# A change to a kernel

A Trainium2 kernel in Tile for eight cores. Each change is traced through the code before it is run; then its result is given, and at the end why.

## The inputs

From the reference program:

~~~python
kernel_name = 'mk_prb_d2_jaxref_r4_c83c49'
~~~

The reference program's inputs, by name, type and shape, before any split over the cores:

~~~text
L0_attn_x: bfloat16 [4, 2048, 256]
L0_attn_Wa: bfloat16 [256, 256]
L0_attn_Wx: bfloat16 [256, 256]
L0_attn_ba: bfloat16 [256]
L0_attn_bx: bfloat16 [256]
L0_attn_Lam: bfloat16 [256]
L0_ffn_Wq: bfloat16 [256, 1024]
L0_ffn_bq: bfloat16 [1024]
L0_ffn_Wk: bfloat16 [256, 1024]
L0_ffn_bk: bfloat16 [1024]
L0_ffn_Wv: bfloat16 [256, 1024]
L0_ffn_bv: bfloat16 [1024]
L0_ffn_Wr: bfloat16 [256, 16]
L0_ffn_br: bfloat16 [16]
L0_ffn_Wo: bfloat16 [256, 256]
L0_ffn_bo: bfloat16 [256]
L1_attn_W_q: bfloat16 [256, 256]
L1_attn_b_q: bfloat16 [256]
L1_attn_W_k: bfloat16 [256, 256]
L1_attn_b_k: bfloat16 [256]
L1_attn_W_v: bfloat16 [256, 256]
L1_attn_b_v: bfloat16 [256]
L1_attn_W_o: bfloat16 [256, 256]
L1_attn_b_o: bfloat16 [256]
L1_ffn_W_r: bfloat16 [256, 256]
L1_ffn_W_k: bfloat16 [256, 256]
L1_ffn_W_v: bfloat16 [256, 256]
L1_ffn_mu_r: bfloat16 [256]
L1_ffn_mu_k: bfloat16 [256]
~~~

## The kernel

This version passes the check below. Parts that the changes do not touch are left out, as marked.

~~~python
import math
from contextlib import ExitStack
import numpy as np
from concourse import bass, mybir
from concourse.masks import make_identity
F32 = mybir.dt.float32
BF = mybir.dt.bfloat16
I32 = mybir.dt.int32
U32 = mybir.dt.uint32
AF = mybir.ActivationFunctionType
OP = mybir.AluOpType
ds = bass.ds
LN8 = math.log(8.0)
def input_shard_spec():
    return {
        "L0_attn_x": (("core_a", "core_b"), None, None),
        "L0_attn_Wa": (None, "hbm"),
        "L0_attn_Wx": (None, "hbm"),
        "L0_attn_ba": ("hbm",),
        "L0_attn_bx": ("hbm",),
        "L0_attn_Lam": ("hbm",),
    }
SUM_MAX = 1e25
N_SUMS = 32 + 128
def kernel(tc, ins, outs):
    nc = tc.nc
    pid = nc.partition_id()
    masks = mask_tensors(nc)
    ins = {k: v[tuple(slice(None) for _ in v.shape)] for k, v in ins.items()}
    unsafe = emit(tc, ins, outs[0], pid, masks, False)
    with tc.If(unsafe > 0):
        emit(tc, ins, outs[0], pid, masks, True)
def mask_tensors(nc):
    mask_np = np.zeros((2, 128, 64), np.float32)
    jj_, cc_ = np.meshgrid(np.arange(64), np.arange(64), indexing="ij")
    for p_ in range(2):
        mask_np[p_, :64] = jj_ <= cc_
        mask_np[p_, 64:] = (jj_ <= cc_) if p_ == 1 else (jj_ < cc_)
    me_np = np.zeros((128, 2), np.float32)
    for e_ in range(2):
# ... lines 41 to 51 left out
def emit(tc, ins, out, pid, masks, safe):
    nc = tc.nc
    V, S, G, PE = nc.vector, nc.scalar, nc.gpsimd, nc.tensor
# ... lines 55 to 58 left out
    with ExitStack() as es:
# ... lines 60 to 67 left out
        def psS():
            return s_pool[0].tile([128, 2, 512], F32, name="S", tag="S", bufs=3)
        def psS1():
            return s_pool[0].tile([128, 3, 512], F32, name="S1", tag="S1", bufs=2)
        def tileP():
            if s_pool[1]:
                return s_pool[2].tile([128, 3, 512], BF, name="P1", tag="P1", bufs=2 if safe else 6)
            return s_pool[2].tile([128, 2, 512], BF, name="P", tag="P", bufs=5 if safe else 9)
        def switch_spool():
            s_es.close()
            s_pool[1] = 1
            s_pool[0] = s_es.enter_context(tc.psum_pool(name="psS1", bufs=2, reuse_waits="tile"))
            s_pool[2] = s_es.enter_context(tc.sbuf_pool(name="pP1", bufs=1, reuse_waits="tile"))
        def psA():
            return pp.tile([128, 512], F32, name="acc", tag="acc", bufs=1)
        def psM(shape=(128, 512), dt=F32):
            return pp.tile(list(shape), dt, name="m", tag="m", bufs=1)
        ET = mybir.EngineType
# ... lines 86 to 88 left out
        PB = 7
        x_all = ap_.tile([128, 2, 8, 256], BF, name="x_all")
# ... lines 91 to 94 left out
        identf = cp.tile([128, 128], F32, name="identf")
        make_identity(nc, identf[:])
        ident = cp.tile([128, 128], BF, name="ident")
        V.tensor_copy(ident[:], identf[:])
        epad = cp.tile([128, 384], BF, name="epad")
        G.memset(epad[:], 0.0)
        G.tensor_copy(epad[:, 128:256], identf[:])
        ones = cp.tile([128, 128], BF, name="ones")
        G.memset(ones[:], 1.0)
        onesf = cp.tile([128, 128], F32, name="onesf")
        G.memset(onesf[:], 1.0)
        quarter = cp.tile([128, 1], F32, name="quarter")
        G.memset(quarter[:], 0.25)
        wz = wp.tile([128, 512], BF, name="wz", tag="ts0", bufs=2)
# ... lines 109 to 112 left out
        eps = cp.tile([128, 1], F32, name="eps")
        G.memset(eps[:], 1e-5)
        rsum = cp.tile([128, N_SUMS], F32, name="rsum")
        dum = cp.tile([128, 1], F32, name="dum")
        S.activation(dum[:], eps[:], AF.Sqrt)
        hl8 = cp.tile([128, 1], F32, name="hl8")
        G.memset(hl8[:], -0.5 * LN8)
        def load(eng, name, shape, src, dt=BF):
            t = cp.tile(shape, dt, name="c_" + name)
            eng.dma_start(out=t[:], in_=src)
            return t
        k2 = lambda a: a.rearrange("(k p) n -> p k n", p=128)
        row = lambda a: a.rearrange("(o n) -> o n", o=1)
        col2 = lambda a: a.rearrange("(k p) -> p k", p=128)
        Wa = load(nc.sync, "Wa", [128, 2, 128], k2(ins["L0_attn_Wa"][:, :]))
        Wx = load(nc.sync, "Wx", [128, 2, 128], k2(ins["L0_attn_Wx"][:, :]))
        rgc = cp.tile([128, 3], BF, name="rgc")
# ... lines 130 to 133 left out
        Wqkv = ap_.tile([128, 3, 2, 1024], BF, name="Wqkv", tag="ev")
# ... lines 135 to 140 left out
        b3 = ap_.tile([1, 3, 1024], BF, name="b3", tag="t6")
# ... lines 142 to 152 left out
        c1b = cp.tile([128, 5, 2], BF, name="c1b")
# ... lines 154 to 160 left out
        def newton_rstd(var, n):
            v = wp.tile([128, n], F32, name="nr_v", tag="nr_v%d" % n)
            G.tensor_scalar(v[:], var, 1e-5, None, OP.add)
            ti = wp.tile([128, n], I32, name="nr_t", tag="nr_t%d" % n)
            V.tensor_scalar(ti[:], v[:].bitcast(I32), 1, None, OP.logical_shift_right)
            y = wp.tile([128, n], F32, name="nr_y", tag="nr_y%d" % n)
            V.tensor_scalar(y[:].bitcast(I32), ti[:], -1.0, 1597463007.0, OP.mult, OP.add)
            G.tensor_scalar(v[:], v[:], -0.5, None, OP.mult)
            a = wp.tile([128, n], F32, name="nr_a", tag="nr_a%d" % n)
# ... lines 170 to 175 left out
        ab = cp.tile([128, 3], F32, name="ab")
        am = cp.tile([128, 1], F32, name="am")
        wrf = cp.tile([128, 2, 16], F32, name="wrf")
        G.tensor_copy(wrf[:], Wr[:])
        G.tensor_scalar(ab[:], rgc[:], 0.5, None, OP.mult)
        xnT = ap_.tile([128, 2, 2, 1024], BF, name="xnT", tag="t_xnT")
        xn = ap_.tile([128, 2, 8, 256], BF, name="xn", tag="t_xn")
        mv = cp.tile([128, 2, 8, 2], F32, name="mv")
        ssq = cp.tile([128, 5, 2], F32, name="ssq")
        junk = wp.tile([128, 256], BF, name="junk", tag="ts2", bufs=3)
# ... lines 186 to 189 left out
        for n in range(8):
            for t in range(2):
                if (t, n) not in on_act:
                    st = wp.tile([128, 6], F32, name="bn", tag="bn", bufs=4)
# ... lines 194 to 196 left out
        m2 = cp.tile([128, 5], F32, name="m2")
# ... lines 198 to 202 left out
        sd = cp.tile([128, 16], F32, name="sd")
        S.activation(sd[:].rearrange("p (t n) -> p t n", t=2), mv[:, :, :, 1], AF.Sqrt, bias=eps[:])
        rs = cp.tile([128, 16], F32, name="rs")
        V.reciprocal(rs[:], sd[:])
        nmr = cp.tile([128, 16], F32, name="nmr")
# ... lines 208 to 211 left out
        for t in range(2):
            for n0 in (0, 4):
                for n in range(n0, n0 + 4):
                    j = t * 8 + n
                    if n in (1, 4, 6):
                        S.activation(xn[:, t, n, :], x_all[:, t, n, :], AF.Identity, bias=nmr[:, j:j + 1],
                                     scale=rs[:, j:j + 1])
                    else:
                        V.tensor_scalar(xn[:, t, n, :], x_all[:, t, n, :], mv[:, t, n, 0:1], rs[:, j:j + 1],
                                        OP.subtract, OP.mult)
        S.activation(am[:], ab[:, 2:3], AF.Tanh)
        for t in range(2):
            for n0 in (0, 4):
                tp = s_pool[0].tile([128, 2, 4, 128], BF, name="tpS", tag="S", bufs=3)
# ... lines 226 to 233 left out
                if n0 == 0:
                    S.copy(dst, tp[:])
                else:
                    V.tensor_copy(dst, tp[:])
        tha = ap_.tile([128, 2, 1024], F32, name="tha", tag="b8a")
        thu = ap_.tile([128, 2, 2, 1024], BF, name="thu", tag="b8d")
        sqbt = ap_.tile([128, 2, 2048], BF, name="sqbt", tag="b8e")
        thx, u = thu[:, 0], thu[:, 1]
        sq, bt = sqbt[:, 0, :], sqbt[:, 1, :]
        atat = ap_.tile([128, 2, 2048], F32, name="atat", tag="b16")
        at, at2 = atat[:, 0, :], atat[:, 1, :]
        def gate(W, o, bi, t):
            ps = psS()
            for h in range(2):
                for k in range(2):
                    PE.matmul(ps[:, h, :], lhsT=W[:, k, :], rhs=xnT[:, k, t, h * 512:(h + 1) * 512],
                              start=(k == 0), stop=(k == 1))
            S.activation(o[:, t, :], ps[:].rearrange("p a b -> p (a b)"), AF.Tanh, bias=ab[:, bi:bi + 1], scale=0.5)
        G.tensor_scalar(am[:], am[:], 0.5, 0.5, OP.mult, OP.add)
        G.tensor_scalar(am[:], am[:], 1.0, None, OP.min)
        xm = cp.tile([128, 2], F32, name="xm")
# ... lines 255 to 258 left out
        rt = cp.tile([1, 64], F32, name="rt")
# ... lines 260 to 263 left out
        idx = cp.tile([1, 8], U32, name="idx")
        V.max_index(idx[:], l8, lg)
        V.tensor_scalar(rt[:, 24:25], l8[:, 0:1], -1.0, None, OP.mult)
        e16 = cp.tile([1, 16], F32, name="e16")
# ... lines 268 to 270 left out
        Wqs = cp.tile([128, 2, 4, 64], BF, name="Wqs")
        Wks = cp.tile([128, 2, 4, 64], BF, name="Wks")
        Wvs = cp.tile([128, 2, 4, 64], BF, name="Wvs")
        bsr = cp.tile([1, 3, 4, 64], BF, name="bsr")
# ... lines 275 to 285 left out
        V.reciprocal(rt[:, 32:33], rt[:, 35:36])
        g = rt[:, 40:44]
        V.tensor_scalar(g, rt[:, 36:40], rt[:, 32:33], None, OP.mult)
        gate(Wa, tha, 0, 0)
        gate(Wa, tha, 0, 1)
        gate(Wx, thx, 1, 0)
        for j in range(2, 4):
            V.tensor_copy(Wqs[:, :, j, :], Wq[:, :, ds(hs[j] * 64, 64)])
            V.tensor_copy(Wks[:, :, j, :], Wk[:, :, ds(hs[j] * 64, 64)])
        g_ps = psM()
        for i in range(3):
            for pr in range(2):
                PE.matmul(g_ps[:, 6 + i * 2 + pr:7 + i * 2 + pr],
                          lhsT=bsr[0:1, i, 2 * pr:2 * pr + 2, :].rearrange("p a b -> p (a b)"),
                          rhs=ones[0:1, 0:1], start=True, stop=True, skip_group_check=True)
        PE.matmul(g_ps[:, 0:4], lhsT=onesf[0:1, 0:128], rhs=g, start=True, stop=True, skip_group_check=True)
        PE.matmul(g_ps[0:64, 4:6], lhsT=onesf[0:1, 0:64], rhs=rt[:, 40:44:2], start=True, stop=True,
                  skip_group_check=True, tile_position=(0, 0))
        PE.matmul(g_ps[64:128, 4:6], lhsT=onesf[0:1, 0:64], rhs=rt[:, 41:44:2], start=True, stop=True,
                  skip_group_check=True, tile_position=(0, 64))
        gb = cp.tile([128, 12], F32, name="gb")
        V.tensor_copy(gb[:], g_ps[:, 0:12])
        gall = gb[:, 0:6]
        bsel = gb[:, 6:12].rearrange("p (a b) -> p a b", a=3)
        g2 = cp.tile([128, 2], F32, name="g2")
        V.scalar_tensor_tensor(g2[:], gall[:, 4:6], 0.125, gall[:, 4:6], OP.mult, OP.mult)
        for j in range(4):
            V.tensor_scalar(Wvs[:, :, j, :], Wv[:, :, ds(hs[j] * 64, 64)], gall[:, j:j + 1], None, OP.mult)
        QT = ap_.tile([128, 2, 1024], BF, name="QT")
        KT = ap_.tile([128, 2, 2048], BF, name="KT")
        V0 = ap_.tile([128, 16, 256], BF, name="V0")
        def projQ(pr, hlist=(0, 1)):
            for h in hlist:
                ps = psM()
                for k in range(2):
                    PE.matmul(ps[:], lhsT=Wqs[:, k, 2 * pr:2 * pr + 2, :].rearrange("p a b -> p (a b)"),
                              rhs=xnT[:, k, ds(par, 1), h * 512:(h + 1) * 512], start=(k == 0), stop=(k == 1))
                V.tensor_scalar(QT[:, pr, h * 512:(h + 1) * 512], ps[:], bsel[:, 0, pr:pr + 1], g2[:, pr:pr + 1],
                                OP.add, OP.mult)
        def projK(pr, q, ps=None):
            ps = psM() if ps is None else ps
            for k in range(2):
                PE.matmul(ps[:], lhsT=Wks[:, k, 2 * pr:2 * pr + 2, :].rearrange("p a b -> p (a b)"),
                          rhs=xnT[:, k, q // 2, (q % 2) * 512:(q % 2 + 1) * 512], start=(k == 0), stop=(k == 1))
            V.tensor_scalar(KT[:, pr, q * 512:(q + 1) * 512], ps[:], bsel[:, 1, pr:pr + 1], None, OP.add)
        def projV(kt0):
            ps = psM((128, 2, 256))
            for q in range(2):
                kt = kt0 + q
                for k in range(2):
                    PE.matmul(ps[:, q, :], lhsT=xnT[:, k, kt // 8, (kt % 8) * 128:(kt % 8 + 1) * 128],
                              rhs=Wvs[:, k, :, :].rearrange("p a b -> p (a b)"), start=(k == 0), stop=(k == 1))
            V.tensor_copy(V0[:, kt0:kt0 + 2, :], ps[:])
        at_tv = at.rearrange("p (i two) -> p two i", two=2)
        u_tv = u.rearrange("p t i -> p (t i)").rearrange("p (i two) -> p two i", two=2)
        def wide(kind, a, t):
            ps = psS()
            if kind == "V":
                pv = ps[:].rearrange("p a (b c) -> p (a b) c", b=2)
                for q in range(4):
                    kt = a + q
                    for k in range(2):
                        PE.matmul(pv[:, q, :], lhsT=xnT[:, k, kt // 8, (kt % 8) * 128:(kt % 8 + 1) * 128],
                                  rhs=Wvs[:, k, :, :].rearrange("p a b -> p (a b)"), start=(k == 0), stop=(k == 1))
                V.tensor_copy(V0[:, a:a + 4, :], pv)
                return
            for h in range(2):
                for k in range(2):
                    PE.matmul(ps[:, h, :], lhsT=Wks[:, k, 2 * a:2 * a + 2, :].rearrange("p a b -> p (a b)"),
                              rhs=xnT[:, k, t, h * 512:(h + 1) * 512], start=(k == 0), stop=(k == 1))
            V.tensor_scalar(KT[:, a, t * 1024:(t + 1) * 1024], ps[:].rearrange("p a b -> p (a b)"),
                            bsel[:, 1, a:a + 1], None, OP.add)
        projQ(0, (0,))
        wide("K", 0, 0)
        gate(Wx, thx, 1, 1)
        S.activation(tha[:], tha[:], AF.Exp, bias=hl8[:], scale=-0.5 * LN8)
        wide("V", 0, 0)
        V.tensor_scalar(at_tv, tha[:], 1.0, am[:], OP.min, OP.mult)
        wide("K", 0, 1)
        for kt in (4, 8, 12):
            wide("V", kt, 0)
        G.tensor_tensor(at2, at, at, OP.mult)
        for t in range(2):
            G.tensor_scalar(thx[:, t, :], thx[:, t, :], 1.0, None, OP.add)
            G.tensor_tensor(u_tv[:, t, :], thx[:, t, :], xnT[:, ds(par, 1), t, :].rearrange("p o i -> p (o i)"),
                            OP.mult)
        yt = ap_.tile([128, 2048], BF, name="yt", tag="t6")
        yown = ap_.tile([128, 1024], BF, name="yown")
        yrec = ap_.tile([128, 1024], BF, name="yrec")
        ytv = yt[:].rearrange("p (i two) -> p two i", two=2)
        RG = [list(range(8))]
        def bcast(ev, mine, rep):
            with tc.collective(replica_groups=RG, shared_outs=[ev], sems=1) as cc:
                (recv,) = cc.sems
                cc.remote_dma_broadcast_einops(ev, mine, remote_sem=recv, repeat=rep)
                cc.wait_inc(recv, 16, acquire=[ev])
        def rg_sqrt():
            S.activation(sq, at2, AF.Sqrt, bias=quarter[:], scale=-0.25)
        def rg_bt(t):
            sl = slice(t * 1024, (t + 1) * 1024)
            V.tensor_tensor(bt[:, sl], sq[:, sl], u.rearrange("p t i -> p (t i)")[:, sl], OP.mult)
        def rg_scan(q):
            sl = slice(q * 512, (q + 1) * 512)
            V.tensor_tensor_scan(yt[:, sl], at[:, sl], bt[:, sl], 0.0 if q == 0 else yt[:, q * 512 - 1:q * 512],
                                 OP.mult, OP.add)
        def rg_send():
            ysend = ap_.tile([128, 1024], BF, name="ysend", tag="b8a")
            V.tensor_copy(ysend[:], ytv[:, ds(1 - par, 1), :].rearrange("p o i -> p (o i)"))
            G.tensor_copy(yown[:], ytv[:, ds(par, 1), :].rearrange("p o i -> p (o i)"))
            yev = ap_.tile([128, 8, 1024], BF, name="yev", tag="ev", bufs=1)
            bcast(yev[:], ysend[:], "R p f -> S p R f")
            G.tensor_copy(yrec[:], yev[:, ds(partner, 1), :].rearrange("p o i -> p (o i)"))
        bvg = cp.tile([128, 2], BF, name="bvg")
        crow = cp.tile([1, 256], BF, name="crow")
        c1 = cp.tile([128, 5, 2], F32, name="c1")
        crow1 = cp.tile([1, 256], BF, name="crow1")
        FT = [cp.tile([128, 2, 256], BF, name="FT%d" % i) for i in range(3)]
        WrT, WkT, WvT = FT
        def prep_rows():
            V.tensor_tensor(bvg[:], bsel[:, 2, :], gall[:, 4:6], OP.mult)
            G.tensor_copy(c1[:], c1b[:])
            ps = psM()
            for pr in range(2):
                PE.matmul(ps[0:1, 0:256], lhsT=bvg[:, pr:pr + 1], rhs=Wo[:, pr, :], start=(pr == 0),
                          stop=(pr == 1), skip_group_check=True)
            for k in range(2):
                PE.matmul(ps[0:1, 256:512], lhsT=c1b[:, 2, k:k + 1], rhs=W1o[:, k, :], start=(k == 0),
                          stop=(k == 1), skip_group_check=True)
            V.tensor_tensor(crow[:], ps[0:1, 0:256], bo[:], OP.add)
            V.tensor_tensor(crow1[:], ps[0:1, 256:512], b1o[:], OP.add)
        def prep_w(wi):
            W, WT = (Fr, Fk, Fv)[wi], FT[wi]
            tp = psM((128, 2, 2, 128), BF)
            for dblk in range(2):
                for cblk in range(2):
                    PE.transpose(tp[:, cblk, dblk, :], W[:, dblk, cblk * 128:(cblk + 1) * 128], ident[:])
            V.tensor_scalar(WT[:].rearrange("p k (d c) -> p k d c", d=2), tp[:], 0.5 if wi == 2 else 1.0, None,
                            OP.mult)
        rexp = []
        for e in range(2):
            r_ = cp.tile([128, 4, 4, 32], BF, name="rexp%d" % e)
            G.memset(r_[:], 0.0)
            rexp.append(r_)
        L = {}
        def pB(i0):
            require("rg")
            require("prep")
            X = psM((128, 2, 256))
            for q_ in range(2):
                i = i0 + q_
                PE.matmul(X[:, q_, :], lhsT=ones[0:1, 0:128], rhs=crow[:], start=True, stop=False)
                PE.matmul(X[:, q_, :], lhsT=yown[:, i * 128:(i + 1) * 128],
                          rhs=epad[:, ds(128 - 128 * par, 256)], start=False, stop=False)
                PE.matmul(X[:, q_, :], lhsT=yrec[:, i * 128:(i + 1) * 128],
                          rhs=epad[:, ds(128 * par, 256)], start=False, stop=True)
            V.tensor_tensor(L["x1"][:, i0:i0 + 2, :], X[:],
                            x_all[:, ds(par, 1), i0:i0 + 2, :].rearrange("p o n c -> p (o n) c"), OP.add)
        def alloc_l1():
            L["x1"] = ap_.tile([128, 8, 256], F32, name="x1", tag="b8d")
            L["xn1T"] = ap_.tile([128, 2, 16, 2, 64], BF, name="xn1T", tag="t_xnT")
            L["ppad"] = ap_.tile([128, 2, 1025], BF, name="ppad", tag="b8e")
            G.memset(L["ppad"][:, :, 0:1], 0.0)
            L["K1T"] = ap_.tile([128, 2, 2048], BF, name="K1T", tag="t_xn")
            L["Q1T"] = ap_.tile([128, 2, 2, 1024], BF, name="Q1T", tag="b8a")
            L["V1"] = ap_.tile([128, 16, 8, 64], BF, name="V1", tag="b16")
            V.memset(L["V1"][:, :, :, 16:48], 0.0)
            V.memset(L["V1"][:, :, :, 16:17], 1.0)
            V.memset(L["V1"][:, :, :, 32:33], 1.0)
        hi, lo, lo1, lo2 = [], [], [], []
        clock = [0.0, 0.0]
        last = {}
        phase = [0]
        queues = (("hi", hi), ("lo", lo), ("lo1", lo1), ("lo2", lo2))
        def bg(lst, delay, fn, tag=None):
            if not lst:
                for nm, q in queues:
                    if q is lst:
                        last[nm] = max(last.get(nm, -1e9), clock[0])
            lst.append((delay, fn, tag))
        def pop(nm, q):
            _, fn, _ = q.pop(0)
            last[nm] = clock[0]
            fn()
        def run_bg(n):
            for _ in range(n):
                for nm, q in queues[:3 + phase[0]]:
                    if q and clock[0] >= last.get(nm, -1e9) + q[0][0]:
                        pop(nm, q)
                        break
        def require(tag):
            for nm, q in queues:
                while any(t[2] == tag for t in q):
                    pop(nm, q)
        def flush(q):
            while q:
                q.pop(0)[1]()
        OnTs = {}
        pend = []
        def drain(k):
            while len(pend) > k:
                pend.pop(0)()
        def minus_rows(mr, nq, nh):
            w = 128 // nh
            pad = wp.tile([128, 4, nh, w], BF, name="pad", tag="pad", bufs=1)
            V.memset(pad[:], 0.0)
            V.tensor_scalar(mr[:], mr[:], -1.0, None, OP.mult)
            V.tensor_copy(pad[:, 0:nq, :, 0], mr[:])
            V.tensor_tensor(pad[:, 0:nq, :, 1], mr[:], pad[:, 0:nq, :, 0], OP.subtract)
            tp = psM((128, 4, 128), BF)
            for qt in range(nq):
                PE.transpose(tp[:, qt, :], pad[:, qt, :, :].rearrange("p a b -> p (a b)"), ident[:])
            nm = wp.tile([128, 512], BF, name="nm", tag="nm", bufs=1)
            V.tensor_copy(nm[:, 0:128 * nq], tp[:, 0:nq, :].rearrange("p a b -> p (a b)"))
            return nm
        def units0(c, pr):
            st = {}
            if pr == 0:
                OnTs[c] = wp.tile([128, 2, 512], BF, name="OnT", tag="OnT")
            OnT = OnTs[c]
            def row_max():
                mx = wp.tile([128, 4, 2, 2], F32, name="mx", tag="mx", bufs=1)
                for qt in range(4):
                    for hh in range(2):
                        for a in range(2):
                            s = psS()
                            q0 = c * 512 + qt * 128
                            for h in range(2):
                                PE.matmul(s[:, h, :], lhsT=QT[64 * hh:64 * hh + 64, pr, q0:q0 + 128],
                                          rhs=KT[64 * hh:64 * hh + 64, pr, (2 * a + h) * 512:(2 * a + h + 1) * 512],
                                          start=True, stop=True, tile_position=(64 * hh, 0))
                            V.tensor_reduce(mx[:, qt, hh, a:a + 1], s[:].rearrange("p a b -> p (a b)"), op=OP.max,
                                            axis=mybir.AxisListType.X)
                mr = wp.tile([128, 4, 2], F32, name="mr", tag="mr", bufs=1)
                V.tensor_tensor(mr[:], mx[:, :, :, 0], mx[:, :, :, 1], OP.max)
                st["nm"] = minus_rows(mr, 4, 2)
            def mk(kt):
                def emS():
                    if kt == 0 and safe:
                        require(("q10", "q2", "prep", "none")[2 * c + pr - 1] if c + pr else "none")
                        row_max()
                    s = psS()
                    for hh in range(2):
                        PE.matmul(s[:, hh, :], lhsT=KT[64 * hh:64 * hh + 64, pr, kt * 128:(kt + 1) * 128],
                                  rhs=QT[64 * hh:64 * hh + 64, pr, c * 512:(c + 1) * 512], start=True, stop=not safe,
                                  tile_position=(64 * hh, 0))
                        if safe:
                            PE.matmul(s[:, hh, :], lhsT=ones[64 * hh:64 * hh + 2, 0:128],
                                      rhs=st["nm"][64 * hh:64 * hh + 2, :], start=False, stop=True,
                                      tile_position=(64 * hh, 0))
                    return s
                def emE(s):
                    P = tileP()
                    S.activation(P[:], s[:], AF.Exp)
                    pend.append(lambda: tree(P))
                    return P
                def tree(P):
                    stack = st.setdefault("stk", [])
                    stack.append(P[:])
                    k = kt + 1
                    for n in range({2: 1, 4: 2, 6: 1, 8: 3, 10: 1, 12: 3, 14: 2, 16: 2}.get(k, 0)):
                        b_, a_ = stack.pop(), stack.pop()
                        lev = min(n, 2)
                        o = wp.tile([128, 2, 512], BF, name="ts%d" % lev, tag="ts%d" % lev, bufs=2 if lev < 2 else 3)
                        (G if n == 0 and k in (4, 8) else V).tensor_tensor(o[:], a_, b_, OP.add)
                        stack.append(o[:])
                    if k == 16:
                        st["T"] = stack[0]
                def emPV(P):
                    if kt == 0:
                        st["O"] = psA()
                    O = st["O"]
                    for hh in range(2):
                        j = 2 * pr + hh
                        PE.matmul(O[64 * hh:64 * hh + 64, :], lhsT=V0[:, kt, j * 64:(j + 1) * 64], rhs=P[:, hh, :],
                                  start=(kt == 0), stop=(kt == 15), skip_group_check=True,
                                  tile_position=(0, 64 * hh))
                    if kt == 12:
                        require(("q10", "q2", "prep", "none")[2 * c + pr])
                    if kt == 15:
                        drain(0)
                        O_sb = wp.tile([128, 512], F32, name="O_sb", tag="O_sb")
                        V.tensor_copy(O_sb[:], O[:])
                        rx = wp.tile([128, 8, 64], BF, name="rx", tag="rx")
                        def n1():
                            T = st["T"]
                            nat = psM()
                            for qt in range(4):
                                for hh in range(2):
                                    PE.matmul(nat[:, qt * 2 + hh:qt * 2 + hh + 1],
                                              lhsT=T[:, hh, qt * 128:(qt + 1) * 128], rhs=ones[:, 0:1], start=True,
                                              stop=True, skip_group_check=True)
                            rn = rsum[:, 16 * c + 8 * pr:16 * c + 8 * pr + 8]
                            V.reciprocal(rn, nat[:, 0:8])
                            V.tensor_copy(rx[:], rn[:, :, None].broadcast_to([128, 8, 64]))
                        def n2():
                            R = psM()
                            for qt in range(4):
                                PE.matmul(R[:, qt * 128:(qt + 1) * 128],
                                          lhsT=rx[:, 2 * qt:2 * qt + 2, :].rearrange("p a b -> p (a b)"),
                                          rhs=ident[:], start=True, stop=True, skip_group_check=True)
                            V.tensor_tensor(OnT[:, pr, :], O_sb[:], R[:], OP.mult)
                            if pr == 1:
                                last["lo"] = clock[0]
                                last["lo1"] = clock[0] + 18000
                                pass
                                post0(c, OnT)
                                if c == 1:
                                    ffn(1)
                        bg(hi, 5400 if pr == 0 else 2600, n1)
                        bg(hi, 1700, n2)
                return emS, emE, emPV, 904
            return [mk(kt) for kt in range(16)]
        own = {}
        def post0(c, OnT):
            q = lo
            vv = wp.tile([128, 4], F32, name="vv1", tag="vv1")
            mv1 = wp.tile([128, 4, 2], F32, name="mv1", tag="mv1")
            own[c] = wp.tile([128, 2, 512], BF, name="xown", tag="xown")
            def pX(n):
                require("rg")
                require(("b", c))
                x1 = L["x1"]
                X = psM((128, 2, 256))
# ... lines 609 to 616 left out
                sts = [wp.tile([128, 6], F32, name="bn", tag="bn", bufs=4) for _ in range(2)]
# ... lines 618 to 621 left out
            def pT():
                rsl.append(newton_rstd(mv1[:, :, 1], 4))
            def pTa():
                rs = rsl[0]
                for n in range(4):
                    i = 4 * c + n
                    xo = wp.tile([128, 256], BF, name="xo", tag="xo", bufs=4)
                    V.tensor_scalar(xo[:], L["x1"][:, i, :], mv1[:, n, 0:1], rs[:, n:n + 1], OP.subtract, OP.mult)
                    xos.append(xo)
            def pT2():
                tp = psM((128, 2, 4, 128), BF)
                for n in range(4):
                    for k in range(2):
                        PE.transpose(tp[:, k, n, :], xos[n][:, k * 128:(k + 1) * 128], ident[:])
                V.tensor_copy(own[c][:].rearrange("p k (n c) -> p k n c", n=4), tp[:])
                ev = ap_.tile([128, 8, 1024], BF, name="xev", tag="ev", bufs=1)
                bcast(ev[:], own[c][:].rearrange("p k i -> p (k i)"), "R p f -> S p R f")
                evs.append(ev)
            def pC():
# ... lines 641 to 648 left out
                for h in range(2):
                    bg(lo1, 0, lambda h=h: pK(1, h), (c, 1))
                for h in range(2):
                    bg(lo1, 0, lambda h=h: pV(8 * c + 4 * h, 1), (c, 1))
            def pQ(m):
                ps = psM()
                for k in range(2):
                    PE.matmul(ps[:], lhsT=W1q[:, k, m * 128:(m + 1) * 128], rhs=own[c][:, k, :], start=(k == 0),
                              stop=(k == 1))
                qb = wp.tile([128, 512], BF, name="qb", tag="qb")
                V.tensor_scalar(qb[:], ps[:], c1[:, 0, m:m + 1], None, OP.add)
                for e in range(2):
                    V.tensor_scalar(L["Q1T"][:, m, e, c * 512:(c + 1) * 512], qb[:], me[:, e:e + 1], None, OP.mult)
            def pK(m, h):
                ps = psM()
                r0 = 8 * c + 4 * h
                for k in range(2):
                    PE.matmul(ps[:], lhsT=W1k[:, k, m * 128:(m + 1) * 128],
                              rhs=L["xn1T"][:, k, r0:r0 + 4, :, :].rearrange("p a b j -> p (a b j)"),
                              start=(k == 0), stop=(k == 1))
                V.tensor_scalar(L["K1T"][:, m, r0 * 128:(r0 + 4) * 128], ps[:], c1[:, 1, m:m + 1], None, OP.add)
            def pV(kt0, m):
                ps = psM((128, 4, 128))
                for q_ in range(4):
                    for k in range(2):
                        PE.matmul(ps[:, q_, :],
                                  lhsT=L["xn1T"][:, k, kt0 + q_, :, :].rearrange("p b j -> p (b j)"),
                                  rhs=W1v[:, k, m * 128:(m + 1) * 128], start=(k == 0), stop=(k == 1))
                psv = ps[:].rearrange("p q (j e d) -> p q j e d", j=4, e=2)
                for e in range(2):
                    V.tensor_copy(L["V1"][:, kt0:kt0 + 4, 4 * m:4 * m + 4, 48 * e:48 * e + 16], psv[:, :, :, e, :])
            xos, rsl, evs = [], [], []
            for n in (0, 2):
                bg(lo, 900 if n == 0 else 0, lambda n=n: pX(n), (c, 0))
            bg(lo, 0, pT, (c, 0))
            bg(lo, 4400, pTa, (c, 0))
            bg(lo, 900, pT2, (c, 0))
            for m in range(2):
                bg(lo, 900, lambda m=m: pQ(m), (c, m))
            bg(lo, 7200, pC, (c, 0))
            if c == 1:
                for h in range(2):
                    bg(lo, 900 if h == 0 else 0, lambda h=h: pK(0, h), (c, 0))
                for h in range(2):
                    bg(lo, 0, lambda h=h: pV(8 * c + 4 * h, 0), (c, 0))
        def wide1():
            require((0, 0))
            ps = psS()
            for h in range(2):
# ... lines 698 to 711 left out
        def ffn(c):
            F = {}
            def f0():
                for nm, tg_ in (("xp", "ts0"), ("df", "ts0"), ("xr", "ts1"), ("xk", "ts1"), ("kk", "ts2")):
                    F[nm] = wp.tile([128, 2, 512], BF, name=nm, tag=tg_, bufs=3 if nm == "kk" else 2)
                xp, df, xr, xk = F["xp"], F["df"], F["xr"], F["xk"]
                G.tensor_copy(xp[:], L["ppad"][:, :, ds(512 * c + par, 512)])
                G.tensor_tensor(df[:], own[c][:], xp[:], OP.subtract)
                for k in range(2):
                    for dst, mu in ((xk, 4), (xr, 3)):
                        G.tensor_scalar(dst[:, k, :], df[:, k, :], c1[:, mu, k:k + 1], None, OP.mult)
                        G.tensor_tensor(dst[:, k, :], dst[:, k, :], xp[:, k, :], OP.add)
            def fk(d):
                xk, kk = F["xk"], F["kk"]
                ps = psM()
                for k in range(2):
                    PE.matmul(ps[:], lhsT=WkT[:, k, d * 128:(d + 1) * 128], rhs=xk[:, k, :], start=(k == 0),
                              stop=(k == 1))
                V.tensor_scalar(kk[:, d, :], ps[:], 0.0, None, OP.max)
                G.tensor_tensor(kk[:, d, :], kk[:, d, :], kk[:, d, :], OP.mult)
            ths = {}
            def fr(n):
                rp = psM((128, 2, 256))
                for q_ in range(2):
                    tk = slice((n + q_) * 128, (n + q_ + 1) * 128)
                    for k in range(2):
                        PE.matmul(rp[:, q_, :], lhsT=F["xr"][:, k, tk], rhs=WrT[:, k, :], start=(k == 0), stop=(k == 1))
                th = wp.tile([128, 2, 256], BF, name="th", tag="th", bufs=1)
                V.tensor_copy(th[:], rp[:])
                ths[n] = th
            def fr2(n):
                th = ths[n]
                S.activation(th[:], th[:], AF.Tanh, scale=0.5)
                ths[n] = th
            def fv(n):
# ... lines 747 to 751 left out
                f = wp.tile([128, 2, 256], F32, name="f", tag="f", bufs=1)
                V.scalar_tensor_tensor(f[:], ths[n][:], 1.0, vp[:], OP.add, OP.mult)
                i = 4 * c + n
                if c == 0:
                    for q_ in range(2):
                        finish(i + q_, f[:, q_, :])
                else:
                    G.tensor_tensor(L["x1"][:, i:i + 2, :], L["x1"][:, i:i + 2, :], f[:], OP.add)
            q = lo2
            tg = ("f", c)
            bg(q, 0, f0, tg)
            bg(q, 15000, lambda: fk(0), tg)
            bg(q, 1200, lambda: fk(1), tg)
            for n in (0, 2):
                bg(q, 1200, lambda n=n: fr(n), tg)
                bg(q, 2600, lambda n=n: fr2(n), tg)
                bg(q, 700, lambda n=n: fv(n), tg)
        CH = [(0, 512), (512, 384), (896, 128)]
        Ons = {}
        def units1(ci, m, e):
# ... lines 772 to 774 left out
            if gi == 0:
                Ons[ci] = wp.tile([128, 4, 512], BF, name="On", tag="On", bufs=1)
# ... lines 777 to 780 left out
            if wc == 512:
                order = full + [dg[i] for p in (6, 5, 4) for i in (p, 6 - p)] + [dg[3]]
            else:
                order = full + dg
            rows, cur, o = [], [], 0
# ... lines 786 to 796 left out
            banks = [(j, b) for b in rows for j in range(4)]
            tot = lambda b: b[1][-1][2] + b[1][-1][3]
            fulls = [b for b in banks if tot(b) == 512]
            part = [b for b in banks if tot(b) < 512]
            groups = [fulls[3 * i:3 * i + 3] for i in range(len(fulls) // 3)]
            rest = fulls[3 * (len(fulls) // 3):]
            if rest:
                groups.append(rest + ([part.pop(0)] if part else []))
            while part:
                groups.append(part[:3])
# ... lines 807 to 810 left out
            def row_max():
                nq = wc // 128
                mx = wp.tile([128, 4, 4, 4], F32, name="mx1", tag="mx1", bufs=1)
# ... lines 814 to 827 left out
                mr = wp.tile([128, 4, 4], F32, name="mr1", tag="mr1", bufs=1)
                V.tensor_reduce(mr[:], mx[:], op=OP.max, axis=mybir.AxisListType.X)
                st["nm"] = minus_rows(mr, 4, 4)
            def mk(ui, gr):
                def view(t):
                    ws = [tot(b) for b in gr]
                    if all(w == ws[0] for w in ws):
                        return t[:, 0:len(gr), 0:ws[0]]
                    return t[:].rearrange("p a b -> p (a b)")[:, 0:sum(ws)]
                def emS():
                    if ui == 0:
                        require((min(ci, 1), m))
                        if safe:
                            row_max()
# ... lines 842 to 855 left out
                                              skip_group_check=True, tile_position=(32 * j, 0))
                    if safe:
                        V.tensor_scalar(view(s), view(s), 80.0, None, OP.min)
                    return s
                def emE(s):
                    P = tileP()
                    S.activation(view(P), view(s), AF.Exp)
                    bi = 0
                    while bi < len(gr):
                        sp = gr[bi][1]
                        be = bi
                        while be < len(gr) and gr[be][1] == sp:
                            be += 1
                        for kt, a, o, w in sp:
                            d0 = 64 * kt - q0c
                            if d0 < 0 or a >= d0 + 64:
                                continue
                            mo = a - d0
                            mw = min(64 - mo, w)
                            v = P[:, bi:be, o:o + mw]
                            V.tensor_tensor(v, v, maskb[:, None, mo:mo + mw].broadcast_to([128, be - bi, mw]),
                                            OP.mult)
                        bi = be
                    return P
                def emPV(P):
                    if ui == 0:
                        st["O"] = psA()
                    O = st["O"]
                    mx = max(len(b[1]) for b in gr)
                    for si in range(mx):
                        for bi, (j, sp) in enumerate(gr):
                            if si < len(sp):
                                kt, a, o, w = sp[si]
                                st["n"] += 1
                                PE.matmul(O[32 * j:32 * j + 32, a:a + w],
                                          lhsT=V1[:, kt, 4 * m + j, 32 * e:32 * e + 32], rhs=P[:, bi, o:o + w],
                                          start=(j not in seen), stop=(st["n"] > npv - 4), skip_group_check=True,
                                          tile_position=(0, 32 * j))
                                seen.add(j)
                    if ui == len(groups) - 1:
                        norm1(ci, m, e, O, On)
                cols = sum(tot(b) for b in gr)
                return emS, emE, emPV, cols * 0.833 + 51
            return [mk(ui, gr) for ui, gr in enumerate(groups)]
        def sums_ok():
            ge = wp.tile([128, N_SUMS], F32, name="ge", tag="ge", bufs=1)
            V.tensor_scalar(ge[:], rsum[:], 1.0 / SUM_MAX, None, OP.is_ge)
            good = wp.tile([128, 1], F32, name="good", tag="good", bufs=1)
            V.scalar_tensor_tensor(ge[:], rsum[:], SUM_MAX, ge[:], OP.is_le, OP.mult, accum_out=good[:])
            goodb = wp.tile([128, 1], BF, name="goodb", tag="goodb", bufs=1)
            V.tensor_copy(goodb[:], good[:])
            tot = psM()
            PE.matmul(tot[:, 0:1], lhsT=ones[:], rhs=goodb[:], start=True, stop=True)
            bad = wp.tile([128, 1], F32, name="bad", tag="bad", bufs=1)
            V.tensor_scalar(bad[:], tot[:, 0:1], 128.0 * N_SUMS, None, OP.is_lt)
            flag["mine"] = bad
        flag = {}
        def finish(i, addend):
            last_one = i == 7 and not safe
            wide_ = 258 if last_one else 256
            ob = wp.tile([128, 258], BF, name="ob", tag="ob", bufs=4)
            V.tensor_tensor(ob[:, 0:256], addend, L["x1"][:, i, :], OP.add)
            if last_one:
                V.tensor_copy(ob[:, 256:258], flag["mine"][:].broadcast_to([128, 2]))
            ev = ap_.tile([128, 8 * 258], BF, name="oev", tag="oev", bufs=2)
            ev = ev[:, 0:8 * wide_].rearrange("p (r f) -> p r f", r=8)
            bcast(ev, ob[:, 0:wide_], "R p f -> S p R f")
            if last_one:
                fl = wp.tile([1, 1], F32, name="fl", tag="fl", bufs=1)
                V.tensor_reduce(fl[:], ev[0:1, :, 256], op=OP.max, axis=mybir.AxisListType.X)
                fi = wp.tile([1, 1], I32, name="fi", tag="fi", bufs=1)
                V.tensor_copy(fi[:], fl[:])
                flag["all"] = fi
                for t, eng in enumerate((nc.sync, S)):
                    eng.dma_start(out=ov[i][:, :, 256 * t:256 * t + 256], in_=ev[:, t:8:2, 0:256])
            else:
                nc.sync.dma_start(out=ov[i], in_=ev.rearrange("p (b t) f -> p b (t f)", b=4))
        def norm1(ci, m, e, O, On):
            q0c, wc = CH[ci]
            nq = wc // 128
            gi = 2 * m + e
            O_sb = wp.tile([128, 512], BF, name="O_sb", tag="O_sb1")
            V.tensor_copy(O_sb[:, 0:wc], O[:, 0:wc])
            x1 = L["x1"]
            def n1():
                nat = psM()
                for qt in range(nq):
                    PE.matmul(nat[:, qt * 4:qt * 4 + 4], lhsT=O_sb[:, qt * 128:(qt + 1) * 128],
                              rhs=ident[:, 16 * (1 - e):128:32], start=True, stop=True, skip_group_check=True)
                r0 = 32 + 16 * (q0c // 128) + 4 * nq * gi
                rn = rsum[:, r0:r0 + 4 * nq].rearrange("p (a b) -> p a b", b=4)
                V.reciprocal(rn, nat[:, 0:4 * nq].rearrange("p (a b) -> p a b", b=4))
                V.tensor_copy(rexp[e][:, 0:nq, :, 16 * e:16 * e + 16],
                              rn[:, :, :, None].broadcast_to([128, nq, 4, 16]))
                if ci == 2 and gi == 3 and not safe:
                    sums_ok()
            def n2():
                R = psM()
                for qt in range(nq):
                    PE.matmul(R[:, qt * 128:(qt + 1) * 128],
                              lhsT=rexp[e][:, qt, :, :].rearrange("p a b -> p (a b)"), rhs=ident[:],
                              start=True, stop=True, skip_group_check=True)
                V.tensor_tensor(On[:, gi, 0:wc], O_sb[:, 0:wc], R[:, 0:wc], OP.mult)
            def pj(n, w):
                if n == 0 and ci > 0:
                    require(("f", 1))
                gs = range(4) if ci == 0 else (range(3) if gi == 2 else (3,))
                X = psM((128, 2, 256))
                for q_ in range(w):
                    tk = slice((n + q_) * 128, (n + q_ + 1) * 128)
                    for a, g_ in enumerate(gs):
                        PE.matmul(X[:, q_, :], lhsT=On[:, g_, tk], rhs=W1o[:, g_ // 2, :], start=(a == 0),
                                  stop=(ci > 0 and gi == 3))
                    if ci == 0 or gi == 2:
                        PE.matmul(X[:, q_, :], lhsT=ones[0:1, 0:128], rhs=crow1[:], start=False, stop=True)
                i = q0c // 128 + n
                if gi == 2 or ci == 0:
                    V.tensor_tensor(x1[:, i:i + w, :], X[:, 0:w, :], x1[:, i:i + w, :], OP.add)
                else:
                    for q_ in range(w):
                        finish(i + q_, X[:, q_, :])
            bg(hi, 1200, n1)
            bg(hi, 1200, n2)
            if gi >= (2 if ci else 3):
                for n in range(0, nq, 2):
                    bg(hi, 1200 if n == 0 else 0, lambda n=n: pj(n, min(2, nq - n)))
                if ci == 0 and gi == 3:
                    phase[0] = 1
                    bg(hi, 0, lambda: (ffn(0), last.__setitem__("lo2", clock[0])))
        ov = out[:, :, :].flatten().rearrange("(b i p f) -> i p b f", b=4, i=8, p=128, f=512)
        bg(lo, 0, lambda: projQ(1, (0,)), "q10")
        for q_ in range(4):
            bg(lo, 0, lambda q_=q_: projK(1, q_), "q10")
        bg(lo, 0, lambda: projQ(0, (1,)), "q2")
        bg(lo, 0, lambda: projQ(1, (1,)), "q2")
        bg(lo, 0, prep_rows, "prep")
        for wi in range(3):
            bg(lo, 0, lambda wi=wi: prep_w(wi), "prep")
        bg(hi, 6500, rg_sqrt, "rg")
        for t in range(2):
            bg(hi, 1800, lambda t=t: rg_bt(t), "rg")
        for q_ in range(4):
            bg(hi, 1000, lambda q_=q_: rg_scan(q_), "rg")
        bg(hi, 0, rg_send, "rg")
        bg(hi, 1800, alloc_l1, "rg")
        for i0 in (0, 2, 4, 6):
            bg(lo, 0, lambda i0=i0: pB(i0), ("b", i0 // 4))
        last["hi"] = 0.0
        U0 = []
        for c in range(2):
            for pr in range(2):
                U0 += units0(c, pr)
        if safe:
            def run_all():
                while any(q for _, q in queues):
                    nm, q = next((nm, q) for nm, q in queues if q)
                    pop(nm, q)
            def one(un):
                P = un[1](un[0]())
                drain(0)
                un[2](P)
                run_all()
            for un in U0:
                one(un)
            wide1()
            switch_spool()
            for ci in range(len(CH)):
                for m in range(2):
                    for e in range(2):
                        for un in units1(ci, m, e):
                            one(un)
            return None
        Ss, Pq = {}, {}
        n0 = len(U0)
        for i in range(3):
            Ss[i] = U0[i][0]()
        U1 = []
        S1 = {}
        for p in range(n0 // 2):
            for i in (2 * p, 2 * p + 1):
                Pq[i] = U0[i][1](Ss.pop(i))
                clock[0] += U0[i][3]
            for i in (2 * p + 3, 2 * p + 4):
                if i < n0:
                    Ss[i] = U0[i][0]()
            if 2 * p + 4 == n0:
                wide1()
            if 2 * p + 2 == n0:
                switch_spool()
                for m in range(2):
                    for e in range(2):
                        U1 += units1(0, m, e)
                for i in range(2):
                    S1[i] = U1[i][0]()
            run_bg(1)
            drain(3)
            for i in (2 * p, 2 * p + 1):
                U0[i][2](Pq.pop(i))
            run_bg(1)
            drain(2 if 2 * p + 2 < n0 else 0)
        i = 0
        nch = 1
        Pq1 = {}
        while i < len(U1):
            Pc = U1[i][1](S1.pop(i))
            clock[0] += U1[i][3]
            if i + 2 >= len(U1) and nch < len(CH):
                for m in range(2):
                    for e in range(2):
                        U1 += units1(nch, m, e)
                nch += 1
            if i + 2 < len(U1):
                S1[i + 2] = U1[i + 2][0]()
            Pq1[i] = Pc
            if i >= 1:
                U1[i - 1][2](Pq1.pop(i - 1))
            run_bg(1)
            i += 1
        U1[-1][2](Pq1.pop(len(U1) - 1))
        assert not lo and not lo2
        while hi or lo:
            flush(hi)
        ms.close()
        return nc.values_load(flag["all"][0:1, 0:1], min_val=0, max_val=1)
~~~

## The check

Each version is built for the chip and then run in the instruction-level simulator with its race detector on. The run must end, and the outputs must be finite and agree with the reference within bounds. A version can fail by a data race, a semaphore race, a deadlock, NaN or inf, wrong values, a read of memory that it has not written, or a refusal by the build. The simulator fills memory that was never written with NaN and refuses most reads of bytes that still belong to an earlier tile. Tile gives a tile its slot at its first write; tiles of one tag take their slots in the order in which the code first writes them, while other ready work may be reordered; a deadlock over slots is found when the kernel is built. The race detector takes semaphore waits and drains, with what follows from them, as order. Queue order serves between TensorE's matmuls and transposes, except in the row-tile case below; on another engine it does not order a compute instruction's write after an earlier compute instruction's read, whatever the distance. It also counts as data races, when nothing orders them, two engines on one PSUM bank and 32-partition quadrant, reads included; two matmuls from different row tiles of one tiling mode into one bank and quadrant; and two Pool instructions in which different Q7 cores both read or both write the same 16 partitions, the cores being counted from each operand's start partition. A wait on an engine's compute instruction covers its earlier compute instructions. Most reads of SBUF or PSUM bytes last written under another tensor's name are refused, padding included.

## Change 1, to the kernel above

~~~diff
--- before.py
+++ after.py
@@ -441,6 +441,7 @@
             V.tensor_tensor(L["x1"][:, i0:i0 + 2, :], X[:],
                             x_all[:, ds(par, 1), i0:i0 + 2, :].rearrange("p o n c -> p (o n) c"), OP.add)
         def alloc_l1():
+            last["lo"] = clock[0]
             L["x1"] = ap_.tile([128, 8, 256], F32, name="x1", tag="b8d")
             L["xn1T"] = ap_.tile([128, 2, 16, 2, 64], BF, name="xn1T", tag="t_xnT")
             L["ppad"] = ap_.tile([128, 2, 1025], BF, name="ppad", tag="b8e")
@@ -999,7 +1000,7 @@
         bg(hi, 0, rg_send, "rg")
         bg(hi, 1800, alloc_l1, "rg")
         for i0 in (0, 2, 4, 6):
-            bg(lo, 0, lambda i0=i0: pB(i0), ("b", i0 // 4))
+            bg(lo, 9000 if i0 == 0 else 0, lambda i0=i0: pB(i0), ("b", i0 // 4))
         last["hi"] = 0.0
         U0 = []
         for c in range(2):
~~~

### Trace

1. Hunk 1 adds `last["lo"] = clock[0]` at the head of `alloc_l1`, a Python-side timestamp touching no chip instruction. Hunk 2 changes the delay of the `pB(0)` entry in `lo` from 0 to 9000; the tags `("b", 0)`, `("b", 1)` and the list order stay. Only emission order can change: `pB` uses psum tag "m", `x1` (tag "b8d"), `yown`, `yrec`, `x_all`.

2. Name check: `last` and `clock` are defined after `alloc_l1`, but it runs only when popped. `last` is mutated by item, so no local shadows it. Closed.

3. The clock gains 2*904 = 1808 per pair p, with two `run_bg(1)` per p.
 - p=0 to 2 pop six `lo` entries.
 - p=3 (7232): `rg_sqrt`, then the last "q2".
 - p=4 (9040 >= 9032): `rg_bt(0)`, `prep_rows`.
 - p=5: `rg_bt(1)`, `prep_w(0)`. p=6: `rg_scan(0)`, `prep_w(1)`.
 - p=7 (14464): `rg_scan(1)`, `prep_w(2)`, so `last["lo"]`=14464. Unit 15 appends n1 (5400) and n2 (1700) to `hi`.

4. Before, at p=8 (16272) the second `run_bg` popped `pB(0)`, whose `require("rg")` pulled scan 3, `rg_send` and `alloc_l1` forward. After: `pB` needs 23464, so p=8 emits only scan 2; p=9 (18080) scan 3 and `rg_send`; p=10 (19888 >= 19880) `alloc_l1`, setting `last["lo"]`=19888. `pB(0)` is now due at 28888. The "rg" entries keep their mutual order, so `ysend` before `Q1T` on "b8a" and the other tag successions of these entries are unchanged.

5. Side effect: n1 of unit 15 is due 5400 after `alloc_l1`, at 25288, hence p=13 (25312) instead of p=11 (21696); n2 falls at p=14. Does this hurt `st["T"]`? The tree at k=16 does two adds, so T lies in tag "ts1" with 2 buffers. The next group's k=4 takes the other slot and k=8 (unit 23) needs T's slot. `pend` keeps two trees, so tree(23) is written at the end of p=12, now before n1's reads of T. Previously n1 came first.

6. Is that a cycle? The k=8 `V.tensor_tensor` into "ts1" waits for the `nat` matmuls. These need T (written at unit 15), `ones` and the "m" slot, whose previous holder is `prep_w(2)`'s `tp`, consumed at p=7. None depends on tree(23).
 - Even with PE in code order, ahead of `nat` stand PV(24), PV(25) and S matmuls for units 29, 30. They need exp(26) and exp(27).
 - Those exps need P slots of units 17 and 18 (9 buffers), whose trees and PVs are complete without k=8.
 - Thus `nat` runs, T is released, and the add proceeds. The cost is a stall. T is a distinct tile until release, so its data is not overwritten.

7. Other tiles held by the later n1/n2: the `O_sb` of unit 15 is read by n2 at p=14, and the next `O_sb` is written at unit 31, p=15. `rx` is next written by n1 at p=17. The "m" order is nat, R, then X of `pB`: each is consumed by its own V instruction, so one buffer suffices.

8. `pB` trips: p=15 (28928 >= 28888) emits `pB(0)`, then `pB(2)`; p=16 emits `pB(4)`, `pB(6)`. Unit 31 appends n1 to an empty `hi` at 28928; n1 pops at p=17 (32544), n2 at p=18 (34352). There `post0(0)` runs with `lo` empty, as before. Its `pX` still has `require(("b", c))`, and all four `pB` precede it in `lo` anyway. `x1` is written before it is read.

9. Does `wide1` at p=30 still find its data? `post0(0)` registered tags `(0, 0)` at p=18, and `require((0, 0))` pops them. Parts of `wide1` and `post0` are left out, but their queue state from p=18 is unchanged, so `assert not lo and not lo2` sees the same state as before.

10. Safe variant: `run_all` and `require` ignore delays and `hi` drains first, so `alloc_l1` still precedes `pB`; the order is identical. Collectives keep the same order on every core because `clock` is compile-time. No engine, operand, bank or size changes. Cross-engine order still comes from the dependencies of each tile; the Trainium skill requires PSUM to be guarded by bank and quadrant, and "m" accesses remain chained by tile.

11. Weighing: the riskiest new access is tree(23)'s write into T's "ts1" slot ahead of n1 in the code. It closes on `nat = psM()` with `lhsT=T[...]`, whose inputs are all ready independently. Neither a cycle nor an unwritten read follows, so the forecast is a pass; a builder objection to the inverted slot order is the residue.

Verdict before the run: it passes the check (chance of passing: 86 in 100).

### Result

The version passed the check.

## Why change 1 passed

A near version deadlocked:

~~~text
concourse.bass_interp.DeadlockException: Deadlock detected!
Tile ts1_932 (needed by I-933, InstTensorTensor from kernel.py::548) is waiting for a slot of tag 'ts1' (without tag= or offset=, a tile's tag is its name) of pool 'work' (bufs=2); all of that tag's slots are held by ts1_818, ts1_898.
Tile P_1007 (needed by I-1008, InstActivation from kernel.py::537) is waiting for a slot of tag 'P' (without tag= or offset=, a tile's tag is its name) of pool 'pP0' (bufs=9); all of that tag's slots are held by P_1005, P_916, P_918, P_936, P_938, P_952, P_954, P_972, P_974.
[cut]
~~~

From that version to this one:

~~~diff
--- before.py
+++ after.py
@@ -429,4 +429,5 @@
         L = {}
         def pB(i0):
+            require("rg")
             require("prep")
             X = psM((128, 2, 256))
@@ -441,4 +442,5 @@
                             x_all[:, ds(par, 1), i0:i0 + 2, :].rearrange("p o n c -> p (o n) c"), OP.add)
         def alloc_l1():
+            last["lo"] = clock[0]
             L["x1"] = ap_.tile([128, 8, 256], F32, name="x1", tag="b8d")
             L["xn1T"] = ap_.tile([128, 2, 16, 2, 64], BF, name="xn1T", tag="t_xnT")
@@ -998,5 +1000,6 @@
         bg(hi, 0, rg_send, "rg")
         bg(hi, 1800, alloc_l1, "rg")
-        bg(hi, 9000, lambda: [bg(lo, 0, lambda i0=i0: pB(i0), ("b", i0 // 4)) for i0 in (0, 2, 4, 6)], "rg")
+        for i0 in (0, 2, 4, 6):
+            bg(lo, 9000 if i0 == 0 else 0, lambda i0=i0: pB(i0), ("b", i0 // 4))
         last["hi"] = 0.0
         U0 = []
~~~

The weak place is the "ts1" slot holding T of unit 15. T is freed only by the `nat` matmuls of n1. The k=8 tree of the next group (unit 23) needs that slot and is emitted at the end of p=12.

In the passing version the 9000 delay sits in `lo`: `bg(lo, 9000 if i0 == 0 else 0, ...)`. So n1 follows `alloc_l1` directly in `hi`: 19888 + 5400 = 25288, emitted at p=13. The TensorE work ahead of it needs exps only up to unit 27, whose P slots come from units 17 and 18, already free.

The near version queued the delay in `hi`: `bg(hi, 9000, lambda: [...], "rg")`. `hi` pops in order, so the lambda goes at p=15 (28928) and n1 only at 34328, p=18 (not run as a trace). With the k=8 add stuck, both "ts0" slots stay held and P tiles from unit 24 on are not freed. Nine of them are units 24 to 32; exp(33) waits. In the code `nat` now stands behind PV(33), which needs exp(33): with TensorE in code order, a cycle. The message fits: `ts1_932` waits on two held slots, and `P_1007` on nine, likely units 24 to 32 and unit 33. The rule comes from the code's slot counts and the message.

On a chip. No chip run of this version is shown, and a pass in the simulator leaves that open.

The trace in hindsight. The forecast was right, and step 6 decided it, with the tree and n1 order of step 5. Recounting the clock (1808 per pair) gives p=13 for n1, p=15 for `pB(0)` and p=18 for the last n2, as stated. 

Step 6 closes the case but does not measure the margin: n1 could slip to p=15 and still precede the work that needs exp(33). Steps 7 and 9 rest partly on left-out lines, the pool `wp` and the parts of `wide1` and `post0`. The run settles the residue of step 11: the builder accepted the inverted order of tree(23) and n1.

To carry over. When a delay is added to an in-order background queue, check which slot-releasing entries wait behind it, and count the tiles that must be allocated before the release is emitted against that tag's buffers.
